# A change to a kernel

A Trainium2 kernel in Tile. Each change is traced through the code before it is run; then its result is given, and at the end why.

## The inputs

From the reference program:

~~~python
kernel_name = 'mk_flamingo_gated_d4_seqx_r4_ef3dc3'
~~~

The reference program's inputs, by name, type and shape:

~~~text
x: float32 [8, 256, 256]
ctx_1024: float32 [8, 256, 256]
mask_1x1xSxS2_bk1: bool [1, 1, 256, 256]
mask_BxS2_bf0: bool [8, 256]
g_xattn: float32 [4]
g_ffn: float32 [4]
L0_xattn_Wq: float32 [256, 256]
L0_xattn_Wk: float32 [256, 256]
L0_xattn_Wv: float32 [256, 256]
L0_xattn_Wo: float32 [256, 256]
L0_ffn_Wr: float32 [256, 8]
L0_ffn_br: float32 [8]
L0_ffn_W_up: float32 [4, 256, 682]
L0_ffn_b_up: float32 [4, 682]
L0_ffn_W_down: float32 [8, 682, 256]
L0_ffn_b_down: float32 [8, 256]
L1_xattn_Wq_w: float32 [256, 256]
L1_xattn_Wq_b: float32 [256]
L1_xattn_Wk_w: float32 [256, 256]
L1_xattn_Wk_b: float32 [256]
L1_xattn_Wv_w: float32 [256, 256]
L1_xattn_Wv_b: float32 [256]
L1_xattn_Wo_w: float32 [256, 256]
L1_xattn_Wo_b: float32 [256]
L1_ffn_rhs: float32 [256, 256]
L2_xattn_wq: float32 [256, 256]
L2_xattn_bq: float32 [256]
L2_xattn_wk: float32 [256, 256]
L2_xattn_bk: float32 [256]
L2_xattn_wv: float32 [256, 256]
L2_xattn_bv: float32 [256]
L2_xattn_wo: float32 [256, 256]
L2_xattn_bo: float32 [256]
L2_ffn_w1_w: float32 [1024, 256]
L2_ffn_w1_s: float32 [1024]
L2_ffn_w2_w: float32 [1024, 256]
L2_ffn_w2_s: float32 [1024]
L2_ffn_h1_w: float32 [1024, 1024]
L2_ffn_h1_s: float32 [1024]
L2_ffn_h2_w: float32 [1024, 1024]
L2_ffn_h2_s: float32 [1024]
L2_ffn_w3_w: float32 [256, 1024]
L2_ffn_w3_s: float32 [256]
L3_xattn_Wq: float32 [256, 256]
L3_xattn_bq: float32 [256]
L3_xattn_Wkv: float32 [256, 512]
L3_xattn_bkv: float32 [512]
L3_xattn_Wo: float32 [256, 256]
L3_xattn_bo: float32 [256]
L3_ffn_router_w: float32 [8, 256]
L3_ffn_w1: float32 [8, 256, 1024]
L3_ffn_w2: float32 [8, 1024, 256]
~~~

## The kernel

This version passes the check below. Parts that the changes do not touch are left out, as marked.

~~~python
import heapq
from contextlib import ExitStack
import numpy as np
import concourse.bass as bass
import concourse.tile as tile
from concourse import mybir
from concourse.masks import make_identity
from concourse._compat import with_exitstack
F32 = mybir.dt.float32
F32R = mybir.dt.float32r
BF16 = mybir.dt.bfloat16
I32 = mybir.dt.int32
# ... lines 13 to 17 left out
P = 128
B, S, D = 8, 256, 256
N = B * S
NT = N // P
H, DK = 16, 16
HP = 32
NG = 4
# ... lines 25 to 39 left out
class Plan:
    SWITCH = 1.3
    def __init__(self, hop, pe, **free):
        self.hop = hop
        self.pe = pe
        self.free, self.waiting = {k: list(range(n)) for k, n in free.items()}, {k: [] for k in free}
        self.queue, self.busy = {e: [] for e in "PDA"}, dict.fromkeys("PDA", 0.0)
        self.happened, self.hoping = set(), {}
        self.events, self.now, self.count, self.alive, self.table = [], 0.0, 0, 0, None
# ... lines 49 to 65 left out
    def obey(self, p, c):
        while c is not None:
# ... lines 68 to 77 left out
            if kind == "some":
                n = min(c[2], len(self.free[what]))
                if n == 0:
                    p[2] = None
                    self.waiting[what].append((p[0], self.count, p, lambda number: [number]))
                    return
                value = [self.free[what].pop(0) for _ in range(n)]
            elif kind == "get":
                if not self.free[what]:
                    p[2] = None
                    self.waiting[what].append((p[0], self.count, p, lambda number: number))
# ... lines 89 to 129 left out
    def run(self, gens):
# ... lines 131 to 135 left out
        assert self.alive == 0, (self.alive, {k: len(v) for k, v in self.waiting.items()}, self.hoping.keys())
@with_exitstack
def flamingo_kernel(ctx: ExitStack, tc: tile.TileContext, a: dict, out: bass.AP):
    nc = tc.nc
    const = ctx.enter_context(tc.tile_pool(name="const", bufs=1))
    xp = ctx.enter_context(tc.tile_pool(name="x", bufs=1))
# ... lines 142 to 150 left out
    def psum_m(name, k=None):
        nonlocal n_m
        if k is None:
            k, n_m = n_m % banks, n_m + 1
        return ps_m.tile([P, 512], F32, tag=f"m{k}", name=name)
    def psum_o(name):
        return psum_m(name) if ps_o is None else ps_o.tile([P, 512], F32, tag="o", name=name)
    def open_psum(stack, n, m, o):
# ... lines 159 to 162 left out
        ps_o = stack.enter_context(tc.tile_pool(name=f"ps_o{n}", bufs=o, space=PSUM)) if o else None
    def open_ffn(stack, l):
        nonlocal sm, rt, big
        sm = stack.enter_context(tc.tile_pool(name=f"ffn_small{l}", bufs=2))
        rt = stack.enter_context(tc.tile_pool(name=f"route{l}", bufs=1))
        big = stack.enter_context(tc.tile_pool(name=f"hidden{l}", bufs=2))
    x_t = []
    for i in range(NT):
        x_t.append(xp.tile([P, D], F32, tag=f"x{i}", name=f"x{i}"))
# ... lines 172 to 206 left out
    cols = const.tile([P, P], I32, tag="cols", name="cols")
    nc.gpsimd.iota(cols, pattern=[[1, P]], base=P, channel_multiplier=-1)
# ... lines 209 to 229 left out
    def load_in(l, n, bias, pool, packed, queue=nc.sync):
# ... lines 231 to 253 left out
    def load_v(l, w, pool):
        w["wv"] = pool.tile([P, 2, D], F32, tag=f"wv{l}", name=f"wv{l}")
        nc.sync.dma_start(out=w["wv"], in_=a[f"wv{l}"].rearrange("(c p) n -> p c n", p=P))
        if l > 0:
            w["vb"] = pool.tile([1, D], F32, tag=f"vb{l}", name=f"vb{l}")
# ... lines 259 to 286 left out
    ctxT = []
# ... lines 288 to 308 left out
        for _ in range(3):
# ... lines 310 to 330 left out
        bank = yield "get", "m"
        yield "P", 0.6
        ps = psum_m(f"lnps{n}_{b}", bank).rearrange("p (c t n) -> p c t n", c=2, t=2)
# ... lines 334 to 338 left out
        bank, ps = yield from turn(n, b, xn, rows)
# ... lines 340 to 354 left out
        ps = ps.rearrange("p (t n) -> p t n", t=2)
# ... lines 356 to 362 left out
                nc.tensor.matmul(ps[:, t, :], ones_f[0:1, :], w["vb"], start=False, stop=True)
        return ps
    def step_x(l, b, w, oT, ng):
        bank = yield "get", "m"
        bias = w.get("ob")
# ... lines 368 to 386 left out
    class KeyLayer:
        def __init__(self, l, w, pool, places):
# ... lines 389 to 391 left out
            for k in range(places):
                if l == 0:
                    V = pool.tile([P, 2, H, HP], F32, tag=f"V{l}_{k}", name=f"V{l}_{k}", bufs=1)
# ... lines 395 to 399 left out
        def through(self, b):
            l, w = self.l, self.w
            place = yield "get", f"layer{l}"
            if l > 0:
                kv = act.tile([P, 2 * NG * S], F32, tag=f"kv{l}", name=f"kv{l}_{b}", bufs=1)
# ... lines 405 to 407 left out
            if l == 0:
                kT = act.tile([P, NG, S], F32, tag=f"kT{l}_{place}", name=f"kT{l}_{b}", bufs=1)
                V = self.V[place]
            else:
                kT = kv[:, 0 : NG * S].rearrange("p (g n) -> p g n", g=NG)
                V = kv[:, NG * S :].rearrange("p (t h d) -> p t h d", t=2, h=H)
            nm = self.nm[place]
            def project(i):
# ... lines 416 to 418 left out
                if l == 0:
                    for c in range(2):
                        nc.tensor.matmul(
                            ps[:, 1, :], w["wk"][:, c, i * P : (i + 1) * P], ctxT[b][:, c, :],
# ... lines 423 to 433 left out
                yield "A", 0.5 * len(groups), None
                for k, g in enumerate(groups):
                    nc.scalar.activation(qT[:, g, :], ps[:, k, :], AF.Identity, bias=w["qb"][:, g : g + 1])
                if l == 0:
                    yield "D", 0.45
                    nc.vector.tensor_scalar(kT[:, i, :], ps[:, 1, :], w["kb"][:, i : i + 1], None, ALU.add)
                yield "put", "m", bank
                yield "set", ("qk", l, b, i)
            def all_values():
                bank = yield "get", "m"
                yield "P", 1.85
                ps = values(l, b, w, psum_m(f"v{l}_{b}", bank))
                yield "D", 0.7
                nc.vector.tensor_copy(V[:, :, :, 0:DK], ps.rearrange("p t (h d) -> p t h d", d=DK))
# ... lines 448 to 451 left out
            for g in range(NG):
# ... lines 453 to 460 left out
                left, take = halves()
                while left:
# ... lines 463 to 485 left out
            for g in range(NG):
# ... lines 487 to 490 left out
                left, take = halves()
                while left:
# ... lines 493 to 510 left out
                yield "start", self.weigh(b, g, n_e, e, V, oT)
# ... lines 512 to 514 left out
            for j in range(4):
                nc.sync.dma_start(
                    out=dn[j * 32 : (j + 1) * 32, :],
                    in_=oT[j * HP + DK : j * HP + DK + 1].rearrange("o g n -> o (g n)").rearrange("o (k c) -> o k c", c=32),
                )
            yield "delay", 3.0
# ... lines 521 to 530 left out
            yield "delay", 2.5
            number = yield "get", "tree"
            R = act.tile([P, NG * S], F32, tag=f"tree{number}", name=f"R{l}_{b}", bufs=1)
            for j in range(4):
                nc.sync.dma_start(out=R[j * HP : (j + 1) * HP, :], in_=rd[j].partition_broadcast(HP))
            yield "delay", 3.0
# ... lines 537 to 550 left out
        def exponentials(self, b, g, k, ps, s, e):
            l = self.l
            yield "A", 1.05, "exp"
# ... lines 554 to 556 left out
        def shift(self, b, gp, qT, nm):
# ... lines 558 to 561 left out
            bank = yield "get", "m"
            yield "P", 0.55
            ps = psum_m(f"nmT{l}_{b}_{gp}", bank)
# ... lines 565 to 571 left out
        def weigh(self, b, g, n_e, e, V, oT):
# ... lines 573 to 575 left out
            bank = yield "get", "m"
            yield "P", 1.05
            po = psum_m(f"av{l}_{b}_{g}", bank)[:, 0:S]
            for kt in range(2):
                for j in range(4):
                    nc.tensor.matmul(
                        po[j * HP : (j + 1) * HP, :], V[:, kt, 4 * g + j, :], e[:, j // 2, j % 2, kt, :],
# ... lines 583 to 585 left out
            yield "A", 0.4, None
# ... lines 587 to 589 left out
    class PackedLayer:
        def __init__(self, l, w):
            self.l, self.w = l, w
        def through(self, b):
            l, w = self.l, self.w
            slot = yield "get", "slot"
            if l == 3:
                yield "await", ("kv3", b)
            kv = act.tile([P, 1280], F32, tag=f"kv_{slot}", name=f"kv{l}_{b}", bufs=1)
            nc.sync.dma_start(out=kv, in_=kvd[l][b])
            kT = kv[:, 0:512].rearrange("p (g n) -> p g n", g=2)
            V = kv[:, 512:].rearrange("p (t h k d) -> p t h k d", t=2, h=8, k=3)
            n_x, xb = yield from normed(2 * l, b)
            qT = act.tile([P, 2, 2, S], F32, tag=f"qT_{slot}", name=f"qT{l}_{b}", bufs=1)
            bank = yield "get", "m"
            yield "P", 1.85
            ps = psum_m(f"q{l}_{b}", bank).rearrange("p (g n) -> p g n", g=2)
# ... lines 607 to 612 left out
            yield "A", 2.2, None
            for g in range(2):
                for k in range(2):
                    nc.scalar.activation(
                        qT[:, g, k, :], ps[:, g, :], AF.Identity, bias=w["qb2"][:, g, k : k + 1], scale=half[:, k : k + 1]
# ... lines 618 to 620 left out
            yield from self.attend(b, qT, kT, V, oT)
            yield from step_x(l, b, w, oT, 2)
            yield "put", "slot", slot
    class HeadLayer(PackedLayer):
        def attend(self, b, qT, kT, V, oT):
            l = self.l
            e, n_e = {}, {}
            def scores(qh, kt):
# ... lines 629 to 631 left out
                left, take = halves()
                while left:
# ... lines 634 to 646 left out
            def copied(qh, kt, i, ps, s):
                yield "A", 1.05, None
# ... lines 649 to 652 left out
            def weights(qh, kt):
# ... lines 654 to 661 left out
                for k in range(2):
                    number = yield "get", "tree"
                    yield "D", 1.25
                    m = act.tile([P, 8, P], F32, tag=f"tree{number}", name=f"hm{l}_{b}_{qh}_{kt}_{k}", bufs=1)
                    if k == 0:
# ... lines 667 to 670 left out
                        yield "A", 1.95, "exp"
# ... lines 672 to 680 left out
            def weigh(qh):
                for kt in range(2):
                    yield "await", ("weights", l, b, qh, kt)
                bank = yield "get", "m"
                yield "P", 1.95
                po = psum_m(f"av{l}_{b}_{qh}", bank)[:, 0:S].rearrange("p (g n) -> p g n", g=2)
                for g in range(2):
                    for kt in range(2):
                        for k in range(2):
                            for j in range(4):
                                nc.tensor.matmul(
                                    po[j * HP : (j + 1) * HP, g, :],
                                    V[:, kt, 4 * g + j, k : k + 2, :].rearrange("p k d -> p (k d)"),
# ... lines 694 to 698 left out
                yield "A", 0.4, None
# ... lines 700 to 707 left out
    class QueryLayer(PackedLayer):
        def __init__(self, l, w, pool):
            super().__init__(l, w)
            self.vz = []
            for k in range(3):
                v = pool.tile([P, 4, 3, DK], F32, tag=f"vz{k}", name=f"vz{l}_{k}", bufs=1)
                nc.gpsimd.memset(v[:, :, 1, :], 0.0)
                self.vz.append(v)
        def attend(self, b, qT, kT, V, oT):
            l = self.l
            def weigh(n, g, kt, n_e, e, m, z):
                for i in range(2):
                    yield "await", ("exponentials", n, i)
                n_v = yield "get", "vz"
# ... lines 722 to 724 left out
                nc.vector.tensor_tensor(
                    v[:, :, 0:3:2, :], V[:, kt, 4 * g : 4 * g + 4, 0:3:2, :],
                    z.unsqueeze(3).to_broadcast([P, 4, 2, DK]), ALU.mult,
                )
                bank = yield "get", "m"
                yield "P", 1.05
                po = psum_m(f"av{l}_{b}_{g}_{kt}", bank)[:, 0:S]
# ... lines 732 to 739 left out
                if kt == 0:
                    yield "A", 0.4, None
# ... lines 742 to 748 left out
            def exponentials(n, i, ps, s, m, z, e):
                yield "D", 1.25
                nc.vector.tensor_reduce(m[:, 2 * i : 2 * i + 2], ps, axis=AX.X, op=ALU.max, negate=True)
                yield "A", 2.85, "exp"
                for jj in range(2):
                    for k in range(2):
                        j = 2 * i + jj
                        nc.scalar.activation(
                            e[:, i, jj, k, :], ps[:, jj, k, :], AF.Exp,
                            bias=m[:, j, k : k + 1], accum_out=z[:, j, k : k + 1],
# ... lines 759 to 761 left out
            for g in range(2):
                for kt in range(2):
# ... lines 764 to 768 left out
                    left, take = halves()
                    while left:
# ... lines 771 to 784 left out
    def halves():
        left = [0, 1]
        def take():
            tiles = yield "some", "s", len(left)
            return [(left.pop(0), s) for s in tiles]
        return left, take
    def keys_and_values(l, b, w, kv):
        ng = NG if l == 2 else 2
        k = kv[:, 0 : ng * S].rearrange("p (g n) -> p g n", g=ng)
        if l == 2:
            mu = lp.tile([1, S], U8, tag="mrow_u8", name=f"mrow_u8{b}")
            nc.sync.dma_start(out=mu, in_=a["mask2"][b : b + 1, :])
            mrow = lp.tile([1, S], BF16, tag="mrow", name=f"mrow{b}")
            nc.gpsimd.tensor_scalar(mrow, mu, BIG, None, ALU.mult)
        for g0 in range(0, ng, 2):
            ps = psum_s(f"k{l}_{b}_{g0}")[:, 0]
            for i in range(2):
                g = g0 + i
                for c in range(2):
                    nc.tensor.matmul(
                        ps[:, i, :], w["wk"][:, c, g * P : (g + 1) * P], ctxT[b][:, c, :],
                        start=(c == 0), stop=(c == 1 and l != 2),
                    )
                if l == 2:
                    nc.tensor.matmul(ps[:, i, :], emask, mrow, start=False, stop=True)
                nc.scalar.activation(k[:, g, :], ps[:, i, :], AF.Identity, bias=w["kb"][:, g : g + 1])
            yield 1700
        ps = values(l, b, w, psum_s(f"v{l}_{b}")[:, 0].rearrange("p t n -> p (t n)"))
        if l == 2:
            nc.scalar.copy(
                kv[:, NG * S :].rearrange("p (t h d) -> p t h d", t=2, h=H)[:, :, :, 0:DK],
                ps.rearrange("p t (h d) -> p t h d", d=DK),
            )
        else:
            V = kv[:, 512:].rearrange("p (t h k d) -> p t h k d", t=2, h=8, k=3)
            for t in range(2):
# ... lines 821 to 826 stand in the diff
        kv = big.tile([P, 4, 2, S], F32, tag="h1", name="kvs3").rearrange("p k c n -> p (k c n)")[:, 0:1280]
        kb = w_pool.tile([P, 2], F32, tag="kb3", name="kb3")
        for g in range(NG):
            nc.sync.dma_start(
                out=kb[(g % 2) * 64 : (g % 2 + 1) * 64, g // 2 : g // 2 + 1],
                in_=a["kb3"][:, g : g + 1].rearrange("(j r) o -> j r o", r=HP)[:, :DK, :],
            )
        for c in range(2):
            nc.sync.dma_start(
                out=wt[:, 0, c, :].rearrange("p (h d) -> p h d", d=DK),
                in_=a["wk3"][c * P : (c + 1) * P, :].rearrange("p (h r) -> p h r", r=HP)[:, :, :DK],
# ... lines 838 to 840 left out
        nc.gpsimd.memset(kv[:, 512:].rearrange("p (t h k d) -> p t h k d", t=2, h=8, k=3)[:, :, :, 1, :], 0.0)
        for b in range(B):
            nc.sync.dma_start(
                out=ctx_t[b // 4][:, b % 4], in_=a["ctxT"][:, b * S : (b + 1) * S].rearrange("(c p) n -> p c n", p=P)
            )
        yield "delay", 14.0
        for b in range(B):
            x = ctx_t[b // 4][:, b % 4]
            bank = yield "get", "m"
            yield "P", 1.85
            ps = psum_m(f"k3_{b}", bank).rearrange("p (g n) -> p g n", g=2)
# ... lines 852 to 856 left out
            yield "A", 1.0, None
            for g in range(2):
                nc.scalar.activation(
                    kv[:, g * S : (g + 1) * S], ps[:, g, :], AF.Identity, bias=kb[:, g : g + 1]
                )
            yield "put", "m", bank
            bank = yield "get", "m"
            yield "P", 2.7
            ps = psum_m(f"v3_{b}", bank).rearrange("p (t n) -> p t n", t=2)
# ... lines 866 to 871 left out
            yield "A", 1.0, None
            V = kv[:, 512:].rearrange("p (t h k d) -> p t h k d", t=2, h=8, k=3)
            for t in range(2):
                nc.scalar.copy(V[:, t, :, 0:3:2, :], ps[:, t, :].rearrange("p (h k d) -> p h k d", k=2, d=DK))
            yield "put", "m", bank
            nc.sync.dma_start(out=kvd[3][b], in_=kv)
            yield "set", ("kv3", b)
            yield "delay", 2.0
# ... lines 880 to 884 left out
    def logits(l, b, xb, wr, lg, br=None):
        bank = yield "get", "m"
        yield "P", 0.95
        ps = psum_m(f"lg{l}_{b}", bank)[:, 0 : 2 * E].rearrange("p (t e) -> p t e", e=E)
# ... lines 889 to 912 left out
    def counts_before(name, oh):
# ... lines 914 to 917 left out
        ps = psum_m(f"before{name}")[:, 0 : NT * E]
# ... lines 919 to 921 left out
    def count_all(name, oh):
# ... lines 923 to 925 left out
        ps = psum_m(f"count{name}")[:, 0:E]
        nc.tensor.matmul(ps, ones_b, c, start=True, stop=True)
        return ps
    def split3(name, src, shape):
        parts = []
        for k in range(3):
            h = rt.tile(shape, BF16, tag=f"sp{k}", name=f"{name}{k}")
            nc.vector.tensor_copy(h, src)
            parts.append(h)
# ... lines 935 to 940 left out
    def ffn0(ctx, l, rows, acc, lg, fill):
        nonlocal fw
# ... lines 943 to 947 left out
        nc.sync.dma_start(out=bd, in_=a["bd0"].partition_broadcast(P))
        wus, wds = [], []
        def load_group(g):
# ... lines 951 to 953 left out
            for e in range(2):
                t = fw.tile([P, len(F0C), D], F32, tag="wb", bufs=3, name=f"wd{g}_{e}")
                full = (F0 // P) * P
                src = a["wd0"][2 * g + e]
                nc.sync.dma_start(out=t[:, 0 : F0 // P, :], in_=src[0:full].rearrange("(c p) n -> p c n", p=P))
# ... lines 959 to 964 stand in the diff
        pT = rt.tile([P, N], F32, tag="pT", name="pT")
        for q in range(2):
            ps = psum_s(f"pT{q}").rearrange("p a b n -> p (a b n)")
            for k in range(8):
                i = 8 * q + k
                w = rt.tile([P, J, E], F32, tag="prr", name=f"prr{i}", bufs=3)
                nc.vector.tensor_copy(w, pr[:, i, :].unsqueeze(1).to_broadcast([P, J, E]))
                nc.tensor.transpose(ps[:, k * P : (k + 1) * P], w.rearrange("p j e -> p (j e)"), ident)
# ... lines 973 to 979 stand in the diff
            ge = rt.tile([P, N], BF16, tag="ge", name=f"ge{r}")
            cnt = rt.tile([P, 1], F32, tag="cnt", name=f"cnt{r}", bufs=2)
# ... lines 982 to 984 left out
            ps = psum_m(f"digit{r}")[:, 0:1]
            nc.tensor.matmul(ps, same_e, ok, start=True, stop=True)
            take = rt.tile([P, 1], I32, tag="take", name=f"take{r}", bufs=2)
            if shift > 0:
                nc.vector.tensor_scalar(take, ps, 1.0, float(1 << shift), ALU.subtract, ALU.mult)
# ... lines 990 to 996 stand in the diff
        nc.vector.tensor_copy(thf, ps[:, 0:E])
        sel = rt.tile([P, NT, E], BF16, tag="sel", name="sel")
        eq = rt.tile([P, NT, E], BF16, tag="eq", name="eq")
# ... lines 1000 to 1016 stand in the diff
        nc.vector.scalar_tensor_tensor(place, late, -float(P), rank, ALU.mult, ALU.add)
        nc.vector.scalar_tensor_tensor(place, place, 1.0, sel, ALU.add, ALU.mult)
        nc.vector.tensor_scalar(place, place, 1.0, None, ALU.subtract)
        minus = rt.tile([P, NT, E], F32, tag="minus", name="minus0")
        nc.vector.tensor_scalar(minus, place, -1.0, None, ALU.mult)
# ... lines 1022 to 1037 stand in the diff
                    nc.vector.tensor_scalar(oh, iota_b, place[:, i, e : e + 1], None, ALU.is_equal)
                nc.tensor.matmul(
                    ps[:, e * 4 : (e + 1) * 4], oh, vals[:, i, e].rearrange("p b v -> p (b v)"),
# ... lines 1041 to 1044 left out
        ids = rt.tile([P, 2 * E], I32, tag="ids", name="ids0")
        nc.vector.scalar_tensor_tensor(ids, lists[:, :, 1], float(P), lists[:, :, 0], ALU.mult, ALU.add)
        sg = rt.tile([P, 2 * E], F32, tag="sg", name="sg0")
        fill(2)
        def gather(g):
            gT = big.tile([P, 2, 512], F32, tag="gT", name=f"gT{g}")
            for k in range(4):
# ... lines 1052 to 1059 left out
                ps = psum_m(f"gTp{s}")[:, 0:D].rearrange("p (c n) -> p c n", c=2)
# ... lines 1061 to 1064 left out
        def up(g, gT, wu):
            mid = big.tile([P, len(F0C), 512], F32, tag="mid", name=f"mid{g}")
            for fc, (f0, fn) in enumerate(F0C):
# ... lines 1068 to 1070 left out
                nc.scalar.activation(mid[:fn, fc, :], ps[:fn], AF.Silu, bias=bu[:fn, g, fc : fc + 1])
# ... lines 1072 to 1089 left out
        for g in range(4):
            mid, wd_g = up(g, gT, wu), wd
            if g < 3:
# ... lines 1093 to 1099 stand in the diff
        r = sm.tile([P, 1], F32, tag="qr", name=f"qr{name}", bufs=4)
        nc.vector.reciprocal(r, scale_out)
        t = sm.tile([P, D], F32, tag="qt", name=f"qt{name}", bufs=1)
# ... lines 1103 to 1107 left out
    def ffn1_operand():
        rT = sm.tile([P, 2, D], F32, tag="rT", name="rT", bufs=1)
        nc.sync.dma_start(out=rT, in_=a["rhs1T"].rearrange("(c p) n -> p c n", p=P))
        yield "delay", 70.0
# ... lines 1112 to 1116 left out
        for c in range(2):
            bank = yield "get", "m"
# ... lines 1119 to 1129 left out
        bank = yield "get", "m"
        yield "P", 1.0
        ps = psum_m("sb1", bank)[:, 0:D]
# ... lines 1133 to 1137 left out
    def ffn1(b):
        yield "get", "ffn1"
# ... lines 1140 to 1142 left out
        for t in range(2):
            i = 2 * b + t
            xq.append(sm.tile([P, D], BF16, tag="xq", name=f"xq{i}"))
            sc.append(sm.tile([P, 1], F32, tag="xsc", name=f"xsc{i}"))
# ... lines 1147 to 1149 left out
        for t in range(2):
            bank = yield "get", "m"
# ... lines 1152 to 1156 left out
            yield "A", 0.4, None
            xqT.append(sm.tile([P, 2, P], BF16, tag="xqT", name=f"xqTs{i}"))
            nc.scalar.copy(xqT[t], ps)
            yield "put", "m", bank
        for t in range(2):
            bank = yield "get", "m"
            yield "P", 0.35
            i = 2 * b + t
            po = psum_m(f"f1_{i}", bank)[:, 0:D]
# ... lines 1166 to 1168 left out
            q = sm.tile([P, D], F32, tag="qt", name=f"qo{i}", bufs=1)
            nc.vector.scalar_tensor_tensor(q, po, sc[t], sb1, ALU.mult, ALU.mult)
            nc.vector.tensor_tensor(x_t[i], x_t[i], q, ALU.add)
# ... lines 1172 to 1193 stand in the diff
        nc.vector.tensor_reduce(low, bits, axis=AX.X, op=ALU.max)
        some = pool.tile([P, 1], BF16, tag="some", name="some", bufs=1)
        nc.vector.tensor_scalar(some, low, 0.0, None, ALU.is_gt)
        bank = yield "get", "m"
        yield "P", 0.3
        ps = psum_m("inexact", bank)[:, 0:1]
        nc.tensor.matmul(ps, ones_b, some, start=True, stop=True)
# ... lines 1201 to 1203 left out
    def ffn2(b, scl, s3, exact):
        yield "get", "ffn2_in"
# ... lines 1206 to 1210 left out
        if exact:
            bank, ps = yield from turn(5, b, xn)
            yield "A", 0.6, None
# ... lines 1214 to 1229 left out
        yield "get", "ffn2"
# ... lines 1231 to 1234 left out
        def load_in(q):
            return [
                load(f"{n}_{b}_{q}", [P, 2, 256], a[f"{n}_2T"][:, q * 256 : (q + 1) * 256]) for n in ("w1", "w2")
# ... lines 1238 to 1245 left out
        todo = [lambda q=q: load_in(q) for q in range(4)]
        todo += [lambda wn=wn, q=q: load_mid(wn, q) for wn in ("h1_2T", "h2_2T") for q in range(4)]
        todo.append(load_out)
        ahead = [todo.pop(0)()]
        def next_weights():
            if todo:
                ahead.append(todo.pop(0)())
            return ahead.pop(0)
# ... lines 1254 to 1257 left out
        def split(x, h, q):
            if exact:
                lo, hi = [t[:, 2 * q : 2 * q + 2, :].rearrange("p c n -> p (c n)") for t in h]
                x = x.rearrange("p c n -> p (c n)")
                yield "A", 0.62, None
# ... lines 1263 to 1265 left out
        def finish(k, q, h, ps, banks_f):
            x = h[0][:, 2 * q : 2 * q + 2, :]
            if exact:
                yield "get", "hq"
            yield "A", 0.95, "silu" if k == 0 else "gelu"
# ... lines 1271 to 1294 left out
        for q in range(4):
            wt = next_weights()
            ps, banks_f = [], []
            for k in range(2):
                yield "get", "f"
                banks_f.append((yield "get", "m"))
                yield "P", 4 * len(parts) * us, None, "low"
                ps.append(psum_m(f"w{k}_{b}_{q}", banks_f[k]).rearrange("p (f n) -> p f n", f=2))
# ... lines 1303 to 1316 left out
        for k, wn in ((2, "h1_2T"), (3, "h2_2T")):
            parts = h
            hd = hidden(wn)
            for q in range(4):
                wt = next_weights()
                yield "get", "f"
                bank = yield "get", "m"
                ps = None
                for f in range(2):
                    for c2 in range(4):
                        yield "await", ("hidden", b, 0 if k == 2 else 2, c2)
                        yield "P", 2 * len(parts) * us, None, "low"
                        if ps is None:
                            ps = psum_m(f"{wn}p_{b}_{q}", bank).rearrange("p (f n) -> p f n", f=2)
# ... lines 1331 to 1341 left out
        yield "get", "f"
        bank = yield "get", "m"
        po = None
        for t in range(2):
            for c2 in range(4):
                yield "await", ("hidden", b, 3, c2)
                yield "P", 2 * len(parts) * us, None, "low"
                if po is None:
                    po = psum_m(f"w3p_{b}", bank).rearrange("p (f n) -> p f n", f=2)
# ... lines 1351 to 1366 left out
    def ffn3(ctx, l, rows, acc, lg):
        nonlocal fw
# ... lines 1369 to 1373 left out
        pp = ctx.enter_context(tc.tile_pool(name="pairs3", bufs=1))
# ... lines 1375 to 1407 left out
        ps = psum_m("count3")[:, 0 : 2 * E]
# ... lines 1409 to 1416 left out
        before = psum_m("before3")[:, 0 : 2 * NT * E].rearrange("p (k t e) -> p k t e", k=2, e=E)
        nc.tensor.matmul(before, tri_b, one, start=True, stop=False)
        nc.tensor.matmul(before, ones_b, last[:, :, Z:, :], start=False, stop=True)
        nb_i = rt.tile([P, E], I32, tag="nb_i", name="nb_i")
# ... lines 1421 to 1437 left out
        slot = rt.tile([P, 2, NT], F32, tag="slot", name="slot")
        nc.vector.tensor_reduce(slot, w, axis=AX.X, op=ALU.add)
        nc.vector.tensor_tensor(slot, slot, pos, ALU.add)
        slot_i = rt.tile([P, 2 * NT], I32, tag="slot_i", name="slot_i")
        nc.vector.tensor_copy(slot_i, slot.rearrange("p k t -> p (k t)"))
        hb_i = rt.tile([P, 2 * NT], I32, tag="hb_i", name="hb_i")
        low_i = rt.tile([P, 2 * NT], I32, tag="low_i", name="low_i")
# ... lines 1445 to 1462 left out
        ps = psum_o("lists3")[:, 0 : 2 * HB]
        at = []
        for j in range(2 * NT):
            at.append(pp.tile([P, P], BF16, tag=f"at{j}", name=f"at{j}"))
            if j % 8 in (1, 4, 6):
                nc.scalar.activation(at[j], iota_b, AF.Abs, bias=minus[:, j : j + 1])
                nc.scalar.activation(at[j], at[j], AF.Relu, bias=ones_f[:, 0:1], scale=-1.0)
# ... lines 1470 to 1478 left out
        src = rt.tile([P, HB], I32, tag="src", name="src3")
# ... lines 1480 to 1485 left out
        be = rt.tile([1, B3], F32, tag="be", name="be")
        nc.vector.tensor_reduce(be, ended, axis=AX.X, op=ALU.add)
        be_i = rt.tile([1, B3], I32, tag="be_i", name="be_i")
        nc.vector.tensor_scalar(be_i, be, float(E - 1), None, ALU.min)
        used_i = rt.tile([1, 1], I32, tag="used_i", name="used_i")
# ... lines 1491 to 1495 left out
        dst = rt.tile([P, HB], I32, tag="dst", name="dst3")
# ... lines 1497 to 1531 left out
        def gather(j):
            gT = big.tile([P, 2, 256], F32, tag="gT", name=f"g3T{j}")
            for k in range(2):
# ... lines 1535 to 1540 left out
                ps = psum_m(f"g3Tp{s}")[:, 0:D].rearrange("p (c n) -> p c n", c=2)
# ... lines 1542 to 1602 left out
    nan2 = const.tile([P, B], F32, tag="nan2", name="nan2")
    inexact = const.tile([P, 1], I32, tag="inexact", name="inexact")
    kvd = {
        l: [dram.tile([P, n], F32, tag=f"kv{l}_{b}", name=f"kvd{l}_{b}") for b in range(B)]
# ... lines 1607 to 1609 left out
    with ExitStack() as A:
        open_psum(A, 0, 4, 0)
        lp = A.enter_context(tc.tile_pool(name="lnA", bufs=2))
        kp = A.enter_context(tc.tile_pool(name="keepA", bufs=1))
        wkv = {}
        def finish_rest(ob):
            yield "delay", 55.0
# ... lines 1617 to 1620 left out
        def attention0(mask_rows):
            nonlocal act, sm
            n = "A" if mask_rows == 1 else "B"
            with ExitStack() as A0:
                act = A0.enter_context(tc.tile_pool(name=f"act{n}", bufs=2))
                wp = A0.enter_context(tc.tile_pool(name=f"w_attn{n}", bufs=1))
                sm = A0.enter_context(tc.tile_pool(name=f"sm{n}", bufs=2))
                if mask_rows == 1:
                    load_context(kp, 0, nc.scalar)
                w0 = load_in(0, "wk", "kb", wp, False)
                w0.update(load_in(0, "wq", "qb", wp, False, nc.scalar))
                mu = wp.tile([1, S], U8, tag="mask_row", name="mask0_row_u8")
                nc.sync.dma_start(out=mu, in_=a["mask0"][0:1, :])
                L0 = KeyLayer(0, w0, wp, 3)
                if mask_rows == 1:
                    L0.mrow = wp.tile([1, S], BF16, tag="mrow0", name="mrow0")
                    nc.gpsimd.tensor_scalar(L0.mrow, mu, BIG, None, ALU.mult)
                    load_x((2, 3))
                    load_context(kp, 1)
                load_v(0, w0, wp)
                if mask_rows == 1:
                    load_x((4, 5))
                    load_context(kp, 2)
                load_o(0, w0, wp, False)
                masks = {}
                for name in ("mask0", "mask0T"):
                    masks[name] = wp.tile([P, 2, 256], U8, tag=f"u_{name}", name=f"{name}_u8")
                    nc.sync.dma_start(out=masks[name], in_=a[name].rearrange("(t p) k -> p t k", p=P))
                row_all = wp.tile([P, S], U8, tag="row_all", name="row_all")
                nc.sync.dma_start(out=row_all, in_=a["mask0"][0:1, :].partition_broadcast(P))
                u2 = wp.tile([P, B, S], U8, tag="mask2_u8", name="mask2_u8")
                nc.sync.dma_start(out=u2, in_=a["mask2"].partition_broadcast(P))
                if mask_rows > 1:
                    L0.mb, L0.mbT = [wp.tile([P, 2, 256], BF16, tag=f"b_{name}", name=f"{name}_b") for name in masks]
                    for o, m in zip((L0.mb, L0.mbT), masks.values()):
                        nc.vector.tensor_scalar(o, m, BIG, None, ALU.mult)
                else:
                    wr0.append(load_router(0, kp, "Wr0"))
                    nc.sync.dma_start(out=br0, in_=a["br0"].partition_broadcast(P))
                    for b in range(3, B):
                        load_x((2 * b, 2 * b + 1))
                        load_context(kp, b)
# ... lines 1663 to 1668 stand in the diff
                    yield "D", 0.4
                    m01 = wp.tile([P, 2, 256], BF16, tag="mask_b", name="mask_b")
                    nc.vector.tensor_copy(m01, masks["mask0T"])
                    bank = yield "get", "m"
                    yield "P", 0.5
                    ps = psum_m("masked0", bank)[:, 0:S]
# ... lines 1675 to 1677 left out
                    nan0 = wp.tile([P, S], F32, tag="nan0", name="nan0")
# ... lines 1679 to 1688 left out
                    yield "delay", 10.0
                    yield "D", 2.8
                    nc.vector.tensor_reduce(nan2, u2, axis=AX.X, op=ALU.min)
                    nc.vector.tensor_scalar(nan2, nan2, -1.0, 1.0, ALU.mult, ALU.add)
# ... lines 1693 to 1699 stand in the diff
                    some = wp.tile([P, 1], BF16, tag="differs", name="differs")
                    nc.vector.tensor_reduce(some, m.rearrange("p t k -> p (t k)"), axis=AX.X, op=ALU.max)
                    bank = yield "get", "m"
                    yield "P", 0.3
                    ps = psum_m("rows_differ", bank)[:, 0:1]
# ... lines 1705 to 1708 left out
                def through0(b):
                    yield "get", "batch0"
                    yield from L0.through(b)
                    yield "put", "batch0"
                    yield from rows_and_logits(0, b, rows[0], acc0, wr0[0], lg, br0)
                plan = Plan(0.2, 1.0, m=4, s=2, batch0=3, layer0=3, xn=2, xnT=2, e=3, tree=1)
# ... lines 1715 to 1723 stand in the diff
        with tc.If(nc.values_load(rows_differ[0:1, 0:1], min_val=0, max_val=1) > 0):
# ... lines 1725 to 1745 stand in the diff
        nonlocal lp, act, fw, sm, big
        n = "C" if exact else "G"
        with ExitStack() as C:
# ... lines 1749 to 1751 left out
            wp = C.enter_context(tc.tile_pool(name=f"w_attn{n}", bufs=1))
            L1 = HeadLayer(1, w_head)
            L2, L3 = KeyLayer(2, {}, wp, 1), QueryLayer(3, {}, wp)
            fw = C.enter_context(tc.tile_pool(name=f"w_ffn{n}", bufs=4))
            sm = C.enter_context(tc.tile_pool(name=f"sm{n}", bufs=2))
            big = C.enter_context(tc.tile_pool(name=f"hidden{n}", bufs=2))
            L2.nan = nan2
            wr3 = []
            scl = wp.tile([P, 4, 8], F32, tag="scl", name="scl")
            s3 = wp.tile([P, D], F32, tag="s3", name="s3")
            def load_late():
                L2.w.update(load_qo(2, wp, False))
                nc.sync.dma_start(out=scl, in_=a["s2"])
                nc.sync.dma_start(out=s3, in_=a["s2_3"].partition_broadcast(P))
                L3.w.update(load_qo(3, wp, True))
                wr3.append(load_router(3, wp, "Wr3T"))
                yield "delay", 60.0
# ... lines 1769 to 1771 left out
            def through(b):
                if b > 1:
                    yield "delay", 15.0
# ... lines 1775 to 1782 left out
            plan = Plan(
                0.5, 1.1, m=4, s=2, f=3, slot=2, layer2=1, ffn1=1, ffn2=1, ffn2_in=1, xn=2, xnT=2, e=5, tree=1, vz=3, hq=2,
            )
            with tc.manual_schedule(engines={mybir.EngineType.PE, mybir.EngineType.DVE, mybir.EngineType.Activation}):
                gens = [through(b) for b in range(B)]
                if exact:
                    gens += [keys_and_values_3(wp), load_late()]
                else:
                    gens.append(load_late())
                    plan.happened.update(("kv3", b) for b in range(B))
                plan.run(gens)
# ... lines 1794 to 1797 left out
def _padded_heads(w):
    o = np.zeros((w.shape[0], H, HP), w.dtype)
    o[:, :, :DK] = w.reshape(-1, H, DK)
    return o.reshape(w.shape[0], H * HP)
def _padded_bias(b, one):
    o = np.zeros((H, HP), np.float32)
    if b is not None:
        o[:, :DK] = b.reshape(H, DK)
    o[:, one] = 1.0
    return o.reshape(NG, 4 * HP).T
def _layout(i):
    f = {k: np.asarray(v) for k, v in i.items()}
    d = {
        "x": f["x"].reshape(N, D),
        "ctxT": f["ctx_1024"].reshape(N, D).T,
# ... lines 1813 to 1820 left out
    attn.append(tuple(t for n in "qkvo" for t in (f[f"{p}W{n}_w"].T, f[f"{p}W{n}_b"])))
    p = "L2_xattn_"
    attn.append(tuple(t for n in "qkvo" for t in (f[f"{p}w{n}"].T, f[f"{p}b{n}"])))
    p = "L3_xattn_"
    wkv, bkv = f[p + "Wkv"], f[p + "bkv"]
    attn.append(
        (f[p + "Wq"], f[p + "bq"], wkv[:, :D], bkv[:D], wkv[:, D:], bkv[D:], f[p + "Wo"], f[p + "bo"])
    )
    for l, (wq, bq, wk, bk, wv, bv, wo, bo) in enumerate(attn):
        d[f"wq{l}"], d[f"wk{l}"] = _padded_heads(wq), _padded_heads(wk)
        d[f"wv{l}"], d[f"wo{l}"] = wv, _padded_heads(wo.T).T
        d[f"qb{l}"], d[f"kb{l}"] = _padded_bias(bq, R_KEYMASK), _padded_bias(bk, R_MAX)
        if l > 0:
            d[f"vb{l}"], d[f"ob{l}"] = bv.reshape(1, D), bo.reshape(1, D)
# ... lines 1835 to 1840 left out
    for n in ("w1", "w2", "h1", "h2", "w3"):
        d[f"{n}_2T"] = f[f"L2_ffn_{n}_w"].T
# ... lines 1843 to 1849 left out
def kernel(**inputs):
# ... lines 1851 to 1863 left out
    return r.results[0]["out_dram"].reshape(B, S, D)
~~~

## The check

Each version is built for the chip and then run in the instruction-level simulator with its race detector on. The run must end, and the outputs must be finite and agree with the reference within bounds. A version can fail by a data race, a semaphore race, a deadlock, NaN or inf, wrong values, a read of memory that it has not written, or a refusal by the build. The simulator fills memory that was never written with NaN and refuses most reads of bytes that still belong to an earlier tile. Tile gives a tile its slot at its first write; tiles of one tag take their slots in the order in which the code first writes them, while other ready work may be reordered; a deadlock over slots is found when the kernel is built.

## Change 1, to the kernel above

~~~diff
--- before.py
+++ after.py
@@ -821,6 +821,42 @@
                 nc.scalar.copy(V[:, t, :, 0:3:2, :], ps[:, t, :].rearrange("p (h k d) -> p h k d", k=2, d=DK))
         nc.sync.dma_start(out=kvd[l][b], in_=kv)
         yield 2600
+    def keys_and_values_1(todo, plan, vb, w, kv):
+        yield "delay", 50.0
+        V = kv[:, 512:].rearrange("p (t h k d) -> p t h k d", t=2, h=8, k=3)
+        while todo and plan.alive > 1:
+            b = todo.pop(0)
+            bank = yield "get", "m"
+            yield "P", 1.85, None, "low"
+            ps = psum_m(f"k1_{b}", bank).rearrange("p (g n) -> p g n", g=2)
+            for g in range(2):
+                for c in range(2):
+                    nc.tensor.matmul(
+                        ps[:, g, :], w["wk"][:, c, g * P : (g + 1) * P], ctxT[b][:, c, :], start=(c == 0), stop=(c == 1)
+                    )
+            yield "A", 1.0, None
+            for g in range(2):
+                nc.scalar.activation(
+                    kv[:, g * S : (g + 1) * S], ps[:, g, :], AF.Identity, bias=w["kb"][:, g : g + 1]
+                )
+            yield "put", "m", bank
+            bank = yield "get", "m"
+            yield "P", 1.85, None, "low"
+            ps = psum_m(f"v1_{b}", bank).rearrange("p (t n) -> p t n", t=2)
+            for t in range(2):
+                for c in range(2):
+                    nc.tensor.matmul(
+                        ps[:, t, :], ctxT[b][:, c, t * P : (t + 1) * P], w["wv"][:, c, :], start=(c == 0), stop=(c == 1)
+                    )
+            yield "D", 0.9
+            for t in range(2):
+                nc.vector.tensor_tensor(
+                    V[:, t, :, 0:3:2, :], ps[:, t, :].rearrange("p (h k d) -> p h k d", k=2, d=DK),
+                    vb.rearrange("p (h k d) -> p h k d", k=2, d=DK), ALU.add,
+                )
+            yield "put", "m", bank
+            nc.sync.dma_start(out=kvd[1][b], in_=kv)
+            yield "delay", 8.0
     def keys_and_values_3(w_pool):
         ctx_t = [big.tile([P, 4, 2, S], F32, tag="h0", name=f"ctx3_{k}") for k in range(2)]
         wt = big.tile([P, 4, 2, S], F32, tag="h1", name="wkv3")
@@ -959,6 +995,7 @@
                 nc.sync.dma_start(out=t[0 : F0 - full, F0 // P, :], in_=src[full:F0])
                 wd.append(t)
             return wu, wd
+        fill(2)
         pr = router(0, lg)
         nc.sync.dma_start(out=rows.rearrange("(t p) n -> p t n", p=P)[:, :, D:], in_=pr)
         J = P // E
@@ -973,7 +1010,7 @@
             nc.scalar.copy(pT[:, q * 1024 : (q + 1) * 1024], ps)
         th = rt.tile([P, 1], I32, tag="th", name="th")
         nc.vector.memset(th, 0)
-        fill(4)
+        fill(1)
         for r, shift in enumerate(SHIFTS):
             cand = rt.tile([P, 1], I32, tag="cand", name=f"cand{r}", bufs=2)
             nc.vector.tensor_tensor(cand, th, digits[:, r : r + 1], ALU.bitwise_or)
@@ -990,7 +1027,7 @@
             else:
                 nc.vector.tensor_scalar(take, ps, 4.0, 0.25, ALU.subtract, ALU.mult)
             nc.vector.tensor_tensor(th, th, take, ALU.bitwise_or)
-            fill(2)
+            fill(1)
         ps = psum_m("thT")[:, 0:P]
         nc.tensor.transpose(ps, th.bitcast(F32).to_broadcast([P, P]), ident)
         thf = rt.tile([P, E], F32, tag="thf", name="thf")
@@ -1000,17 +1037,17 @@
         nc.vector.tensor_tensor(sel, pr, bc_t(thf), ALU.is_gt)
         nc.vector.tensor_tensor(eq, pr, bc_t(thf), ALU.is_equal)
         ps = count_all("_gt", sel)
-        fill(3)
+        fill(1)
         need = rt.tile([P, E], F32, tag="need", name="need")
         nc.vector.tensor_scalar(need, ps, -1.0, float(TOPK0), ALU.mult, ALU.add)
         rank = counts_before("_eq", eq)
-        fill(2)
+        fill(1)
         first = rt.tile([P, NT, E], BF16, tag="first", name="first_eq")
         nc.vector.tensor_tensor(first, rank, bc_t(need), ALU.is_lt)
         nc.vector.tensor_tensor(first, first, eq, ALU.mult)
         nc.vector.tensor_tensor(sel, sel, first, ALU.add)
         rank = counts_before("_sel", sel)
-        fill(2)
+        fill(1)
         late = rt.tile([P, NT, E], BF16, tag="late", name="late")
         nc.vector.tensor_scalar(late, rank, float(P), None, ALU.is_ge)
         place = rt.tile([P, NT, E], F32, tag="place", name="place")
@@ -1022,16 +1059,15 @@
         vals = rt.tile([P, NT, E, 2, 2], BF16, tag="vals", name="vals0")
         early = rt.tile([P, NT, E], BF16, tag="early", name="early")
         nc.vector.tensor_scalar(early, late, -1.0, 1.0, ALU.mult, ALU.add)
-        fill(6)
+        fill(2)
         for b, m in enumerate((early, late)):
             nc.vector.tensor_scalar(vals[:, :, :, b, 0], m, part_f, None, ALU.mult)
             nc.vector.tensor_tensor(vals[:, :, :, b, 1], m, iota_t.unsqueeze(2).to_broadcast([P, NT, E]), ALU.mult)
         ps = psum_o("lists0")[:, 0 : E * 4]
         for e in range(E):
-            fill(1)
             for i in range(NT):
                 oh = rt.tile([P, P], BF16, tag="oh", name=f"oh{e}_{i}", bufs=6)
-                if i % 4 == 2:
+                if i % 5 == 2:
                     nc.scalar.activation(oh, iota_b, AF.Abs, bias=minus[:, i, e : e + 1])
                     nc.scalar.activation(oh, oh, AF.Relu, bias=ones_f[:, 0:1], scale=-1.0)
                 else:
@@ -1093,7 +1129,7 @@
                 wu, wd = load_group(g + 1)
                 gT = gather(g + 1)
             down(g, mid, wd_g)
-        fill(100)
+        fill(100, 0)
     def quantise(name, dst, src, scale_out):
         nc.vector.tensor_reduce(scale_out, src, axis=AX.X, op=ALU.max, apply_absolute_value=True)
         nc.vector.tensor_scalar(scale_out, scale_out, 1e-12, 1.0 / 127.0, ALU.max, ALU.mult)
@@ -1172,22 +1208,22 @@
             yield "put", "m", bank
         yield "put", "ffn1"
     def inexact_weights(pool):
-        bits = pool.tile([P, 512], I32, tag="bits", name="bits", bufs=1)
+        bits = pool.tile([P, 256], I32, tag="bits", name="bits", bufs=1)
         nc.gpsimd.memset(bits, 0)
-        yield "delay", 60.0
+        yield "delay", 45.0
         pieces = [
-            a[f"{n}_2T"].rearrange("(p k) n -> p (k n)", p=P)[:, c * 512 : (c + 1) * 512]
+            a[f"{n}_2T"].rearrange("(p k) n -> p (k n)", p=P)[:, c * 256 : (c + 1) * 256]
             for n, rows_n, cols in TERNARY
-            for c in range(rows_n * cols // P // 512)
+            for c in range(rows_n * cols // P // 256)
         ]
         ahead = []
-        for c in range(len(pieces) + 1):
+        for c in range(len(pieces) + 2):
             if c < len(pieces):
-                ahead.append(pool.tile([P, 512], F32, tag="wcheck", name=f"check_{c}", bufs=2))
+                ahead.append(pool.tile([P, 256], F32, tag="wcheck", name=f"check_{c}", bufs=3))
                 nc.sync.dma_start(out=ahead[-1], in_=pieces[c])
-            if c > 0:
-                yield "delay", 4.0
-                yield "D", 0.7
+            if c > 1:
+                yield "delay", 0.8
+                yield "D", 0.4
                 nc.vector.tensor_tensor(bits, bits, ahead.pop(0).bitcast(I32), ALU.bitwise_or)
         nc.vector.tensor_scalar(bits, bits, LOW, None, ALU.bitwise_and)
         low = pool.tile([P, 1], F32, tag="low", name="low", bufs=1)
@@ -1663,6 +1699,7 @@
                     ob = load_biases(wp)
                     w_head.update(load_qo(1, const, True))
                     wkv.update({l: load_kv(l, kp, l != 2) for l in (1, 2)})
+                    nc.sync.dma_start(out=vb1, in_=a["vb1"].partition_broadcast(P))
                 L0.nan = wp.tile([P, 32], F32, tag="nanc", name="nanc")
                 def keyless():
                     yield "delay", 30.0
@@ -1693,7 +1730,7 @@
                     nc.vector.reciprocal(nan2, nan2)
                     nc.vector.tensor_scalar(nan2, nan2, 0.0, None, ALU.mult)
                     yield "D", 1.5
-                    m = wp.tile([P, 2, 256], BF16, tag="differ", name="differ")
+                    m = wp.tile([P, 2, 256], BF16, tag="mask_b", name="differ")
                     nc.vector.tensor_tensor(
                         m, masks["mask0"], row_all.unsqueeze(1).to_broadcast([P, 2, 256]), ALU.not_equal
                     )
@@ -1715,9 +1752,14 @@
                 gens = [*(through0(b) for b in range(B)), keyless()]
                 if mask_rows == 1:
                     gens += [later_constants(), finish_rest(ob), ffn1_operand(), inexact_weights(wp)]
+                    gens.append(keys_and_values_1(todo, plan, vb1, wkv[1], kvs[1]))
                 with tc.manual_schedule(engines={mybir.EngineType.PE, mybir.EngineType.DVE, mybir.EngineType.Activation}):
                     plan.run(gens)
         rows_differ = kp.tile([P, 1], I32, tag="rows_differ", name="rows_differ")
+        kvs = {1: kp.tile([P, 1280], F32, tag="kv1", name="kvs1")}
+        nc.gpsimd.memset(kvs[1][:, 512:].rearrange("p (t h k d) -> p t h k d", t=2, h=8, k=3)[:, :, :, 1, :], 0.0)
+        vb1 = kp.tile([P, D], F32, tag="vb1", name="vb1")
+        todo = list(range(B))
         wr0 = []
         br0 = kp.tile([P, E], F32, tag="br", name="br0")
         attention0(1)
@@ -1725,21 +1767,21 @@
             load_x(range(NT))
             attention0(S)
         kvp = A.enter_context(tc.tile_pool(name="kvs", bufs=1))
-        kvs = {}
-        for l in (1,):
-            kvs[l] = kvp.tile([P, 1280], F32, tag=f"kv{l}", name=f"kvs{l}")
-            nc.gpsimd.memset(
-                kvs[l][:, 512:].rearrange("p (t h k d) -> p t h k d", t=2, h=8, k=3)[:, :, :, 1, :], 0.0
-            )
         kvs[2] = kvp.tile([P, 2 * NG * S], F32, tag="kv2", name="kvs2")
         pad_values(kvs[2][:, NG * S :].rearrange("p (t h d) -> p t h d", t=2, h=H))
+        left = 2 * len(todo) + 3 * B
         def all_keys_and_values():
+            for b in todo:
+                yield from keys_and_values(1, b, wkv[1], kvs[1])
             for b in range(B):
-                for l in (1, 2):
-                    yield from keys_and_values(l, b, wkv[l], kvs[l])
+                yield from keys_and_values(2, b, wkv[2], kvs[2])
         work = all_keys_and_values()
-        def fill(n):
-            for _ in range(n):
+        def fill(n, keep=6):
+            nonlocal left
+            for _ in range(min(n, left - keep)):
+                next(work)
+                left -= 1
+            if left == 0:
                 next(work, None)
         ffn0(1, rows[0], acc0, lg, fill)
     def late(exact):
~~~

### Trace

1. Hunks in order.
- `keys_and_values_1`: a new generator that uses plan banks "m", `kvs[1]`, `vb1`, `kvd[1][b]`.
- `ffn0`: `fill(2)` is added before `router`, six other fill counts shrink, the per-`e` fill goes, `i % 4` becomes `i % 5`, and the last call is `fill(100, 0)`.
- `inexact_weights`: pieces go from 512 to 256 columns, two loads run ahead, `bufs=3`.
- A DMA into `vb1`.
- `differ` moves to tag "mask_b".
- The generator is appended to `gens`.
- `kvs`, its memset, `vb1` and `todo` move ahead of `attention0(1)`.
- `fill` counts with `left`.

2. Names. `gens.append(keys_and_values_1(todo, plan, vb1, wkv[1], kvs[1]))` runs inside `attention0(1)`. `kvs`, `vb1` and `todo` are assigned above that call, and `wkv.update(...)` is traced earlier in the function. `plan = Plan(...)` stands a line above `gens`. `ffn2` has its own local `todo`, and the `left, take = halves()` lines bind locals. `nonlocal left` finds `left = 2 * len(todo) + 3 * B` in the kernel function. No unbound name is left.

3. Who writes each byte of `kvs[1]` before `dma_start(out=kvd[1][b], in_=kv)`? The tile is 1280 wide. Columns 0 to 511 come from two `activation` calls of 256. Columns 512 to 1279 are 768 = 2·8·3·16: k = 0 and k = 2 come from the DVE add (`0:3:2`), and k = 1 from the `gpsimd.memset` placed before `attention0(1)`. Later batches leave k = 1 alone, so it stays zero. All 1280 columns are covered, for b = 0 as for b = 7.

4. Is the add legal and right? `ps[:, t, :]` is 256 wide, viewed 8×2×16; `vb` is 256 wide, viewed the same way. The output has three free dims, (8, 2, 16), like the `tensor_tensor` into `v[:, :, 0:3:2, :]` in `QueryLayer`. One input is in PSUM and one in SBUF; the Trainium skill's PSUM page allows at most one PSUM tensor input to a VectorE instruction, so this holds. The output is fp32 in SBUF. The bias comes from `a["vb1"]`, which `_layout` reshapes to `(1, D)`, so all partitions get the same D values that the old path added through `ones_f[0:1, :]` times `w["vb"]`. The broadcast has the form of `a["mask0"][0:1, :].partition_broadcast(P)` into `[P, S]`: a one-row source into a two-dim tile. The values agree up to rounding.

5. PSUM of the new generator. `ps` is one `[P, 512]` fp32 bank. g = 0 gets c = 0 (start) and c = 1 (stop), and only then g = 1 starts. The Trainium skill's PSUM page says that a start clears the bank's written-bits and not its data; g = 0 is complete by then, so its numbers stand. The v matmuls have the same nesting over t. The bank is got from "m", tagged by number, and put back after its reader is traced. Each generator trip holds one bank at a time and asks for no other while holding it, so no hold-and-wait over banks arises.

6. Reuse of `kv` across batches. For b = 1 the activation writes columns 0 to 511 while the DMA of b = 0 may still read them. Tile tracks this write after read and makes ACT wait on the DMA's semaphore. That DMA waits on earlier writes (ACT, DVE and the `gpsimd.memset`), so no cycle forms. The same holds for the DVE add. `yield "delay", 8.0` affects the planned order and can affect how many batches are done here.

7. Loop end. `while todo and plan.alive > 1` pops b before its work, and the body always ends in the DMA, so no batch is half done. With all eight done `todo` is empty; with, say, six done it holds [6, 7]. `fill` then gets `left` = 4 + 24 = 28. The work generator yields 2 per layer-1 batch (one key pair, one value) and 3 per layer-2 batch (g0 = 0, 2, then the value). 2·2 + 3·8 = 28, so it matches. With `todo` empty it is 24.

8. `fill` by hand with `left` = 24: `fill(2)` gives 22. Later calls run min(n, left − 6) and stop at 6; when that number is 0, `range(0)` does nothing. `fill(100, 0)` runs the last 6, `left` is 0, and `next(work, None)` runs the tail past the last yield. Each `kvd[2][b]` DMA precedes its final yield. No `next(work)` meets exhaustion, since the count equals the yields. All key and value stores are issued.

9. The moved fills. `fill(2)` before `router(0, lg)` uses `psum_s`, `wkv`, `ctxT` and `kvs[2]`; `pad_values(kvs[2]...)` precedes `ffn0`. Between `ps = count_all(...)` and its read only `psum_s` tiles arise, so the rotating `psum_m` banks are not disturbed. In the list loop, `i % 5 == 2` only sends i = 2, 7, 12 to ACT; `minus` is written before the loop, and both branches build the same one-hot.

10. `inexact_weights`. c = 0 and 1 load only; c = 2 loads the third tile and consumes piece 0; c = 3 takes the slot of piece 0, whose read is already traced. The last two trips, c = len and len + 1, only consume. Consumed are c = 2 to len + 1, which is len pieces. Three slots suffice. Columns of 256 cover every range that 512 covered, and `bits` is zeroed at its new width.

11. `differ` in tag "mask_b", one slot. Both tiles are `[P, 2, 256]` BF16. Could the second tile be written on DVE ahead of the first one's reader? `differ` is read by `tensor_reduce` immediately after its write, with no yield between, so if it comes first it frees at once. If `m01` comes first, its reader is the matmul after `yield "get", "m"` and `yield "P", 0.5`; a cycle needs `differ`'s DVE write to be planned inside that short window, with the matmul's bank then held by DVE work queued behind it. `keyless` writes `m01` after `delay 30.0`; `differ` comes later in the same generator, after a further `delay 10.0`, D 2.8 and D 1.5. Lines 1679 to 1688 are left out, so the steps between are not all visible. The order inside `keyless` puts them apart.

12. Space. During `attention0(1)`, `kp` gains 5120 + 1024 B; `bits` gives back 1024, `wcheck` 1024 and `differ` 1024, so the net is +3072 B. In `ffn0` the 5120 B only move from `kvp` to `kp`, and `vb1` adds 1024. The total cannot be formed from the printed lines, and the growth is small. The rerun `attention0(S)` carries the 6144 B as well, but the tiles of `inexact_weights` are not allocated there.

13. The rerun. `if mask_rows == 1` guards the new generator, so `kvs[1]` and `todo` are untouched inside the `tc.If`. Neither of these two depends on the input masks.

14. Weighing. No fault is certain. What remains are the shared "mask_b" slot and the unseen space total. The riskiest new access is the store of `kv` to `kvd[1][b]`, closed by the memset of k = 1 together with the `0:3:2` adds and the two activations. The forecast is a pass.

Verdict before the run: it passes the check (chance of passing: 85 in 100).

### Result

The version deadlocked.

~~~text
DeadlockException: Deadlock detected!
Tile vb1_168 (needed by I-289, InstDMACopy from kernel.py::1702) is waiting for a slot of tag 'vb1' (without tag= or offset=, a tile's tag is its name) of pool 'keepA' (bufs=1); all of that tag's slots are held by vb1_279.
Tile mrow_u84_6676 (needed by I-6677, InstDMACopy from kernel.py::796) is waiting for a slot of tag 'mrow_u8' of pool 'lnA' (bufs=2); all of that tag's slots are held by mrow_u82_6127, mrow_u83_6216.
Tile mrow2_6129 (needed by I-6130, InstTensorScalarPtr from kernel.py::798) is waiting for a slot of tag 'mrow' of pool 'lnA' (bufs=2); all of that tag's slots are held by mrow0_5995, mrow1_6062.
Tile check_12_811 (needed by I-812, InstDMACopy from kernel.py::1223) is waiting for a slot of tag 'wcheck' of pool 'w_attnA' (bufs=3); all of that tag's slots are held by check_10_787, check_11_791, check_9_768.
Tile sc0_1_1_0_846 (needed by I-847, InstMatmult from kernel.py::505) is waiting for a slot of tag 's1' of pool 'ps_s0' (bufs=1); all of that tag's slots are held by mx0_2_0_0_828.
If the tiles on a line above must be live at the same time, raise bufs= for their tag or give some of them another tag.
  line 1903, in kernel: with tile.TileContext(nc) as tc:
~~~

## Trying a fix

The first line of the message names tag 'vb1' of pool 'keepA', which is `kp`, with bufs=1. Tile vb1_168, needed by I-289, waits at line 1702, the added DMA from `a["vb1"]`; vb1_279 holds the slot. `load_v` makes `w["vb"]` under `tag=f"vb{l}"`, so l = 1 gives the same tag; likely the left-out `load_kv` calls it with `kp`. Its bias is loaded before line 1702 and stays live until the last layer-1 `values`, in `ffn0`'s fills. That use comes behind the DVE adds that read the broadcast tile, so the slot is not freed for the added DMA. The mrow, wcheck and s1 lines of the message look like work stopped behind it. The change's `vb1 = kp.tile(... tag="vb1" ...)` set it off. Both tiles must live together, so the broadcast one needs its own tag. Tag "kv1" meets no other printed `kp` tag.

~~~diff
--- before.py
+++ after.py
@@ -1759,5 +1759,5 @@
         kvs = {1: kp.tile([P, 1280], F32, tag="kv1", name="kvs1")}
         nc.gpsimd.memset(kvs[1][:, 512:].rearrange("p (t h k d) -> p t h k d", t=2, h=8, k=3)[:, :, :, 1, :], 0.0)
-        vb1 = kp.tile([P, D], F32, tag="vb1", name="vb1")
+        vb1 = kp.tile([P, D], F32, tag="vb1_rows", name="vb1_rows")
         todo = list(range(B))
         wr0 = []
~~~

With its own tag the broadcast tile takes a slot that nothing holds, so the DMA at line 1702 is free to run while `w["vb"]` stays live for the fallback. The cost is 1024 bytes per partition over the failing version in `keepA`; the total cannot be formed from the printed lines. The shared "mask_b" slot and the new generator's bank order could still hide a second fault. The message names neither, so a pass is the more likely end. Chance of passing: 85 in 100.

The patched version passed the check.

The pass confirms that the tag was the fault and that the message's other lines were its consequences; the patched version was not run on a chip. The patch cures the fault, adds no order and keeps the whole change, at 1024 bytes more per partition. It does not prove the shared "mask_b" slot or the new bank order safe for other plans. The call of `load_v` by `load_kv` with `kp` was a guess at left-out lines, though the message puts both tiles in that pool. That the bias row still had a reader in `ffn0`'s fills also supposes that the plan left a batch in `todo`, which the printed lines do not show.

## Why change 1 failed

The rule is Tile's, and the message shows it at work: tiles of one tag in one pool share its `bufs` slots, and the first write, not the `tile()` call, takes a slot. So the tile created later could take it first. Before the change the layer-1 bias row was the one printed tile of that tag in `kp`, and the PE added it through `ones_f[0:1, :]`, so no broadcast copy was needed.

On a chip. The build stops while the instructions are being ordered, so no program exists and nothing reaches a chip.

The trace in hindsight. Step 2 tested `vb1` only as a Python name ("No unbound name is left"), and no step compared its tag with those already in `kp`. Step 4 even cites `w["vb"]`, whose printed tag `f"vb{l}"` expands to the clashing one.

Step 5 holds for banks alone. Step 6's "no cycle forms", extended to the DVE add, overlooks that the add also reads `vb1` and so waits for its DMA.

Step 12 counted 1024 B for `vb1` as a new slot. A `[1, D]` tile already reserves those bytes on all partitions, so in the failing version the net was +2048 B, not +3072, and the rerun carried 5120 B, not 6144. With its own tag, in the patched version, the printed sums become right.

Step 14 leaves only the "mask_b" slot and the space total as open risks, but the printed tag `f"vb{l}"` and the call `load_kv(l, kp, l != 2)` already made this clash a suspect. The counts in steps 7, 8 and 10 hold. The "mask_b" sharing that step 11 doubted is unchanged in the patched version and did not deadlock there.

To carry over. When a change adds a tile to an existing pool, expand every formatted tag of that pool (here `f"vb{l}"` with l = 1) and compare it with the new tag. When more tiles of one tag must be live together than `bufs` allows (here two against `bufs=1`), the later first write can be blocked.
